# Rescheduling the score-maxima pieces, value placement and second-batch queries around the attention loop, with Pool work and TensorE fillers moved to match

A Trainium2 kernel in raw Bass, reviewed for correctness before it was run.

## The reference

~~~python
import numpy as np
import jax
import jax.numpy as jnp
def _softmax(x, axis=-1):
    return jax.nn.softmax(x, axis=axis)
def _gelu(x):
    return jax.nn.gelu(x, approximate=True)
def _silu(x):
    return jax.nn.silu(x)
def _sigmoid(x):
    return jax.nn.sigmoid(x)
def _layernorm(x, axis=-1, eps=1e-05):
    m = jnp.mean(x, axis=axis, keepdims=True)
    v = jnp.var(x, axis=axis, keepdims=True)
    return (x - m) / jnp.sqrt(v + eps)
def _scatter_add(tgt, idx, src, axis=0):
    return tgt.at[idx].add(src)
def _segment_sum(src, seg, n):
    return jax.ops.segment_sum(src, seg, n)
kernel_name = 'mk_flamingo_gated_d1_seqx_r8_79acd5'
def setup_inputs(seed: int=0):
    np.random.seed(seed)
    _w = jnp.asarray
    def _rec_inputs():
        import jax
        import jax.numpy as jnp
        _rk = jax.random.key(seed)
        x = -0.0002928 + 1 * jax.random.normal(jax.random.fold_in(_rk, 1), (2, 512, 128), jnp.float32)
        _lenS = 512 - jax.random.randint(jax.random.fold_in(_rk, 7), (2,), 0, max(1, 512 // 4) + 1, jnp.int32)
        _lenS2 = 154 - jax.random.randint(jax.random.fold_in(_rk, 8), (2,), 0, max(1, 154 // 4) + 1, jnp.int32)
        _ctx_1024P = jax.random.normal(jax.random.fold_in(_rk, 11), (2, 16, 128), jnp.float32)
        _ctx_1024c = jax.random.dirichlet(jax.random.fold_in(_rk, 511), 0.3 * jnp.ones((16,), jnp.float32), (2, 154))
        _ctx_1024t = jnp.einsum('bsk,bkd->bsd', _ctx_1024c, _ctx_1024P)
        _ctx_1024t = _ctx_1024t * jax.lax.rsqrt(jnp.mean(jnp.square(_ctx_1024t)) + 1e-12) * 0.953939
        ctx_1024 = -1.39393e-06 + 0.999914 * (_ctx_1024t + 0.3 * jax.random.normal(jax.random.fold_in(_rk, 611), (2, 154, 128), jnp.float32))
        _g = jax.random.normal(jax.random.fold_in(_rk, 9001), (2, 1), jnp.float32)
        _g = jnp.sign(_g) * jnp.maximum(jnp.abs(_g), 1.0) + (_g == 0) * 1.0
        g_xattn = _g[0]
        g_ffn = _g[1]
        return (x, ctx_1024, g_xattn, g_ffn)
    x, ctx_1024, g_xattn, g_ffn = _rec_inputs()
    def _L0_xattn_setup():
        import jax, jax.numpy as jnp
        import numpy as np
        EMBED_DIM = 128
        NUM_HEADS = 16
        HEAD_DIM = EMBED_DIM // NUM_HEADS
        key = jax.random.key(seed)
        ks = jax.random.split(key, 7)
        B, S, E = (2, 256, EMBED_DIM)
        scale = 1.0 / np.sqrt(E)
        return {'query': jax.random.normal(ks[0], (B, S, E), dtype=jnp.float32), 'key': jax.random.normal(ks[1], (B, S, E), dtype=jnp.float32), 'value': jax.random.normal(ks[2], (B, S, E), dtype=jnp.float32), 'Wq': jax.random.normal(ks[3], (E, E), dtype=jnp.float32) * scale, 'Wk': jax.random.normal(ks[4], (E, E), dtype=jnp.float32) * scale, 'Wv': jax.random.normal(ks[5], (E, E), dtype=jnp.float32) * scale, 'Wo': jax.random.normal(ks[6], (E, E), dtype=jnp.float32) * scale}
    _L0_xattn_all = _L0_xattn_setup()
    _L0_xattn_in = {k: v for k, v in _L0_xattn_all.items() if k in ('Wq', 'Wk', 'Wv', 'Wo')}
    del _L0_xattn_all
    def _L0_ffn_setup():
        import jax, jax.numpy as jnp
        import numpy as np
        DIM = 128
        N_EXPERTS = 8
        TOPK = 2
        CAPACITY_FACTOR = 1.25
        B, S = (2, 256)
        def _moe(x, Wr, W1, b1, W2, b2):
            Bsz, Sl, D = x.shape
            E = Wr.shape[1]
            T = Bsz * Sl
            capacity = max(1, int(T * CAPACITY_FACTOR / E))
            xt = x.reshape(T, D)
            probs_full = jax.nn.softmax(xt @ Wr, axis=-1)
            topv, topi = jax.lax.top_k(probs_full, TOPK)
            topv = topv / jnp.sum(topv, axis=-1, keepdims=True)
            onehot = jax.nn.one_hot(topi, E, dtype=x.dtype)
            rank = jnp.cumsum(onehot, axis=0)
            keep = (rank <= capacity).astype(x.dtype) * onehot
            w = jnp.einsum('tk,tke->te', topv, keep)
            h = jax.nn.gelu(jnp.einsum('td,edf->etf', xt, W1) + b1[:, None, :], approximate=False)
            y = jnp.einsum('etf,efd->etd', h, W2) + b2[:, None, :]
            out = jnp.einsum('te,etd->td', w, y)
            return out.reshape(Bsz, Sl, D)
        key = jax.random.key(seed)
        ks = jax.random.split(key, 6)
        D, E, F = (DIM, N_EXPERTS, 4 * DIM)
        x = jax.random.normal(ks[0], (B, S, D), dtype=jnp.float32)
        Wr = jax.random.normal(ks[1], (D, E), dtype=jnp.float32) * (1.0 / np.sqrt(D))
        W1 = jax.random.normal(ks[2], (E, D, F), dtype=jnp.float32) * (1.0 / np.sqrt(D))
        b1 = jnp.zeros((E, F), dtype=jnp.float32)
        W2 = jax.random.normal(ks[3], (E, F, D), dtype=jnp.float32) * (1.0 / np.sqrt(F))
        b2 = jnp.zeros((E, D), dtype=jnp.float32)
        return {'x': x, 'Wr': Wr, 'W1': W1, 'b1': b1, 'W2': W2, 'b2': b2}
    _L0_ffn_all = _L0_ffn_setup()
    _L0_ffn_in = {k: v for k, v in _L0_ffn_all.items() if k in ('Wr', 'W1', 'b1', 'W2', 'b2')}
    del _L0_ffn_all
    return {'x': x, 'ctx_1024': ctx_1024, 'g_xattn': g_xattn, 'g_ffn': g_ffn, 'L0_xattn_Wq': _L0_xattn_in['Wq'], 'L0_xattn_Wk': _L0_xattn_in['Wk'], 'L0_xattn_Wv': _L0_xattn_in['Wv'], 'L0_xattn_Wo': _L0_xattn_in['Wo'], 'L0_ffn_Wr': _L0_ffn_in['Wr'], 'L0_ffn_W1': _L0_ffn_in['W1'], 'L0_ffn_b1': _L0_ffn_in['b1'], 'L0_ffn_W2': _L0_ffn_in['W2'], 'L0_ffn_b2': _L0_ffn_in['b2']}
def reference(x, ctx_1024, g_xattn, g_ffn, L0_xattn_Wq, L0_xattn_Wk, L0_xattn_Wv, L0_xattn_Wo, L0_ffn_Wr, L0_ffn_W1, L0_ffn_b1, L0_ffn_W2, L0_ffn_b2):
    import jax
    import jax.numpy as jnp
    def _L0_xattn_ref(query, key, value, Wq, Wk, Wv, Wo):
        import jax, jax.numpy as jnp
        import numpy as np
        EMBED_DIM = 128
        NUM_HEADS = 16
        HEAD_DIM = EMBED_DIM // NUM_HEADS
        B, Sq, E = query.shape
        Sk = key.shape[1]
        H, D = (NUM_HEADS, HEAD_DIM)
        def split_heads(x, S):
            return x.reshape(B, S, H, D).transpose(0, 2, 1, 3)
        Q = split_heads(query @ Wq.T, Sq)
        K = split_heads(key @ Wk.T, Sk)
        V = split_heads(value @ Wv.T, Sk)
        scores = jnp.einsum('bhqd,bhkd->bhqk', Q, K) / jnp.sqrt(jnp.float32(D))
        causal = jnp.tril(jnp.ones((Sq, Sk), dtype=bool))
        scores = jnp.where(causal[None, None, :, :], scores, -jnp.inf)
        attn = jax.nn.softmax(scores, axis=-1)
        attn = jnp.nan_to_num(attn, nan=0.0)
        out = jnp.einsum('bhqk,bhkd->bhqd', attn, V)
        out = out.transpose(0, 2, 1, 3).reshape(B, Sq, E)
        return out @ Wo.T
    def _L0_ffn_ref(x, Wr, W1, b1, W2, b2):
        import jax, jax.numpy as jnp
        import numpy as np
        DIM = 128
        N_EXPERTS = 8
        TOPK = 2
        CAPACITY_FACTOR = 1.25
        B, S = (2, 256)
        def _moe(x, Wr, W1, b1, W2, b2):
            Bsz, Sl, D = x.shape
            E = Wr.shape[1]
            T = Bsz * Sl
            capacity = max(1, int(T * CAPACITY_FACTOR / E))
            xt = x.reshape(T, D)
            probs_full = jax.nn.softmax(xt @ Wr, axis=-1)
            topv, topi = jax.lax.top_k(probs_full, TOPK)
            topv = topv / jnp.sum(topv, axis=-1, keepdims=True)
            onehot = jax.nn.one_hot(topi, E, dtype=x.dtype)
            rank = jnp.cumsum(onehot, axis=0)
            keep = (rank <= capacity).astype(x.dtype) * onehot
            w = jnp.einsum('tk,tke->te', topv, keep)
            h = jax.nn.gelu(jnp.einsum('td,edf->etf', xt, W1) + b1[:, None, :], approximate=False)
            y = jnp.einsum('etf,efd->etd', h, W2) + b2[:, None, :]
            out = jnp.einsum('te,etd->td', w, y)
            return out.reshape(Bsz, Sl, D)
        return _moe(x, Wr, W1, b1, W2, b2)
    x = x + jnp.tanh(g_xattn[0]) * _L0_xattn_ref(_layernorm(x, axis=-1), ctx_1024, ctx_1024, L0_xattn_Wq, L0_xattn_Wk, L0_xattn_Wv, L0_xattn_Wo)
    x = x + jnp.tanh(g_ffn[0]) * _L0_ffn_ref(_layernorm(x, axis=-1), L0_ffn_Wr, L0_ffn_W1, L0_ffn_b1, L0_ffn_W2, L0_ffn_b2)
    return x
_drawn_inputs = setup_inputs
def setup_inputs(seed=0):
    import zlib
    import numpy as np
    out = dict(_drawn_inputs(seed))
    spreads = {'L0_ffn_b1': (0.0, 0.1), 'L0_ffn_b2': (0.0, 0.1)}
    factors = {}
    for name, (base, spread) in spreads.items():
        noise = np.random.default_rng([zlib.crc32(name.encode()), seed]).standard_normal(out[name].shape)
        drawn = base * np.exp(spread * noise) if base else spread * noise
        out[name] = jnp.asarray(drawn.astype(out[name].dtype))
    for name, factor in factors.items():
        out[name] = (out[name] * factor).astype(out[name].dtype)
    return out
~~~

## The kernel before

This version passed the check below.

Parts that the change does not touch are left out, as marked.

~~~python
from contextlib import ExitStack
import concourse.bass as bass
from concourse import mybir
F32 = mybir.dt.float32
F32R = mybir.dt.float32r
BF16 = mybir.dt.bfloat16
F16 = mybir.dt.float16
U32 = mybir.dt.uint32
ALU = mybir.AluOpType
ACT = mybir.ActivationFunctionType
AX = mybir.AxisListType
P = 128
B, S, D = 2, 512, 128
C = 154
H, HD = 16, 8
T = B * S
NT = T // P
QT = S // P
C1 = C - P
CP = P + 32
Q1 = S - P
E, F = 8, 512
FC = F // P
TOPK = 2
CAP = max(1, int(T * 1.25 / E))
SLOTS = TOPK * CAP
ST = -(-SLOTS // P)
STORED = E - 2
PLACES = (E * SLOTS // P + 1) * P
LAST = SLOTS - (ST - 1) * P
ROW = 132
SCALE = float(HD) ** -0.5
NEG = -1e30
EPS = 1e-5
FAR = 8192.0
NG = 4 * B
VW = 32
ONES_AT = (2 * HD, HD + 1)
SPLIT_FIRST = 4
ON_CHIP = 2
PRODUCTS = ((0, 0), (0, 1), (1, 0))
HALF = P // 2
HH = H // 2
# ... lines 44 to 47 left out
def build(nc, x, ctxT, gx, gf, wqT, wkT, wvT, woT, wr, w1, b1T, w2, b2T, out):
    with ExitStack() as stack:
        def sb(name, shape, dt=F32):
            return stack.enter_context(nc.sbuf_tensor(name, shape, dt))
        def psum(name, shape, dt=F32):
            return stack.enter_context(nc.psum_tensor(name, shape, dt))
        def sem(name):
            return stack.enter_context(nc.semaphore(name))
        slots = nc.dram_tensor("slots", (PLACES, ROW), F32, kind="Internal").ap()
        results = nc.dram_tensor("results", (TOPK * T, D), F32, kind="Internal").ap()
        X = sb("X", [P, NT, D])
        CT = sb("CT", [P, B, P + 4 * 32])
        WQ, WK, WV, WO = (sb(n, [P, D]) for n in ("WQ", "WK", "WV", "WO"))
        WR = sb("WR", [P, E])
# ... lines 62 to 65 left out
        G = sb("G", [P, 2])
# ... lines 67 to 127 left out
        WOT = wo_wr[:, 0:D]
        WRC = wo_wr[:, D:D + E]
        WOR = sb("WOR", [P, E])
# ... lines 131 to 207 left out
        pack_ready, ones_laid = sem("pack_ready"), sem("ones_laid")
        sc_full, sc_free, pv_done = sem("sc_full"), sem("sc_free"), sem("pv_done")
        masked = sem("masked")
        oT_ready = sem("oT_ready")
# ... lines 212 to 234 left out
        out_d = out.rearrange("(n p) d -> p n d", p=P)
        res_d = results.rearrange("(g p n) d -> p g n d", g=TOPK, p=P)
        NPIECES = 4
        blocks = ((0, QT), (QT, NT))
        HALVES = ((QT, QT + 2), (QT + 2, NT))
        BESIDE = [(5, 0, 0), (6, 0, 2)]
        BEHIND = [(5, 0, 1), (6, 0, 3)]
        ROUTER = {2: "weights", 3: 0, 4: 1}
        FOLD = (3, 5, 7, 9)
        FIRST_HEADS = 2
        maxima_todo = [(b, qt, *pieces_of_half(b, qt)[n], P if qt == 0 else C)
                       for b in range(B) for n in range(3) for qt in range(QT) if pieces_of_half(b, qt)[n]]
        maxima_first = maxima_todo[:4]
        shares = ((1, 1, 1, 1, 0), (1, 1, 1, 1, 0), (1, 1, 0, 0, 1), (0, 1, 1, 0, 1), (1, 1, 1, 0, 1), (0, 1, 0, 0, 0))
        def maxima_at(g, n):
            if g >= len(shares):
                return []
            before = len(maxima_first) + sum(sum(x) for x in shares[:g]) + sum(shares[g][:n])
            return maxima_todo[before:before + shares[g][n]]
        homes = []
        block = stack.enter_context(nc.Block())
        @block.sync
        def _(sp):
            sp.dma_start(X[:, 0:QT, :], x_d[:, 0:QT, :]).then_inc(x_in[0], 16)
            sp.dma_start(CT[:, :, 0:C], ctxT[:, :, 0:C]).then_inc(ctx_in, 16)
            sp.dma_start(CT[:, :, C:CP], ctxT[:, :, 0:CP - C]).then_inc(ctx_in, 16)
# ... lines 261 to 275 left out
            for e in range(E):
                if 2 <= e < SPLIT_FIRST:
                    sp.wait_ge(w_split, e - 1)
                if e == SPLIT_FIRST:
                    sp.wait_ge(pv_done, NG - 1)
                if e == SPLIT_FIRST + 2:
                    sp.wait_ge(pv_done, NG)
                sp.dma_start(w1_whole(e), w1[e]).then_inc(w_in[e], 16)
# ... lines 284 to 286 left out
            for e in (ON_CHIP, *range(ON_CHIP), *range(ON_CHIP + 1, E)):
                r = slice(0, ROW) if e >= ON_CHIP else slice(D, ROW)
                sp.dma_start(xs[:, e, :, r], slots[e * SLOTS:e * SLOTS + ST * P, r].rearrange(
                    "(n p) r -> p n r", p=P)).then_inc(xs_in[e], 16)
# ... lines 291 to 300 left out
        def _(pool):
# ... lines 302 to 311 left out
            step(pool.memset(head_mask[:, :, :], 1.0))
            step(pool.affine_select(out=identf[:, :], in_=identf[:, :], compare_op=ALU.not_equal, fill=1.0,
                                    base=0, pattern=[[-1, P]], channel_multiplier=1))
            step(pool.affine_select(out=head_mask[:, :, :], in_=head_mask[:, :, :], compare_op=ALU.is_ge,
                                    fill=0.0, base=0, pattern=[[-HD, 4], [-32, 4]], channel_multiplier=1))
            step(pool.affine_select(out=head_mask[:, :, :], in_=head_mask[:, :, :], compare_op=ALU.is_ge,
                                    fill=0.0, base=HD - 1, pattern=[[HD, 4], [32, 4]], channel_multiplier=-1))
            pool.tensor_tensor(half_mask[:, :, :], head_mask[:, :, 0:2], head_mask[:, :, 2:4],
                               ALU.add).then_inc(consts1, 1)
            step(pool.memset(minus_raw[:, :, :], 0.0))
            step(pool.affine_select(out=minus_raw[:, :, :], in_=minus_raw[:, :, :], compare_op=ALU.not_equal,
                                    fill=-1.0, base=-3 * HD, pattern=[[-32, 4], [-1, 2]],
                                    channel_multiplier=1))
            def packing(dst, part_of):
                for pair, part in enumerate(part_of):
                    m = dst[:, part, :, :, pair, :].rearrange("p i (j a) d -> p i j a d", a=2)
                    last = pool.affine_select(out=m, in_=m, compare_op=ALU.not_equal, fill=1.0, base=0,
                                              pattern=[[-HD, 4], [-32, 2], [-HALF, 2], [-1, HD]],
                                              channel_multiplier=1)
                return last
            def root(tiles, n):
                pool.wait_ge(var_ready, n)
                nc.gpsimd.tensor_tensor(rstd[:, slice(*tiles)], mean_var[:, slice(*tiles), 1],
                                        half[:, slice(*tiles)], ALU.pow).then_inc(rstd_ready, 1)
            step(pool.memset(mask_q[:, :, :], 0.0))
            pool.affine_select(out=mask_q[:, :, :], in_=mask_q[:, :, :], compare_op=ALU.is_ge, fill=NEG,
                               base=0, pattern=[[0, 4], [-1, P]], channel_multiplier=1)
            pool.tensor_copy(identr[:, :], identf[:, :])
            pool.tensor_copy(identb[:, :], identf[:, :]).then_inc(consts2, 1)
            step(pool.memset(block_mask[:, :], 1.0))
            step(pool.affine_select(out=block_mask[:, :], in_=block_mask[:, :], compare_op=ALU.is_ge,
                                    fill=0.0, base=0, pattern=[[-32, 4]], channel_multiplier=1))
            step(pool.affine_select(out=block_mask[:, :], in_=block_mask[:, :], compare_op=ALU.is_ge,
                                    fill=0.0, base=31, pattern=[[32, 4]], channel_multiplier=-1))
            root((0, QT), 1)
            pool.wait_ge(cleared, 1)
            packing(pack_k, [kp for kp, qp in PRODUCTS]).then_inc(pack_ready, 1)
            root((QT, NT), 2)
            packing(pack_q, [qp for kp, qp in PRODUCTS]).then_inc(pack_ready, 1)
            def keys_for_max(b, h0):
                pool.tensor_tensor(kTr[:, b, h0:HH],
                                   kT_part[:, 0, b, 0:C].unsqueeze(1).to_broadcast([P, HH - h0, C]),
                                   half_mask[:, :, :].rearrange("p i j -> p (i j)")[:, h0:HH].unsqueeze(2)
                                   .to_broadcast([P, HH - h0, C]), ALU.mult).then_inc(kTr_ready, 1)
            pool.wait_ge(ctx_in, 32)
            for b in range(B):
                pool.tensor_copy(CT[:, b, CP:P + 4 * 32].rearrange("p (j k) -> p j k", k=32),
# ... lines 359 to 362 left out
            for j in range(4):
                m = mask_k1[32 * j:32 * j + 32, :]
                step(pool.affine_select(out=m, in_=m, compare_op=ALU.is_ge, fill=NEG, base=0,
                                        pattern=[[1, 32]], channel_multiplier=-1))
            pool.memset(ones[:, :], 1.0).then_inc(consts3, 1)
# ... lines 368 to 385 left out
            def later_keys(g):
                pool.wait_ge(sc_free, 3 * g + 3)
                m = p0[:, g % 2, :, 0:P]
                pool.affine_select(out=m, in_=m, compare_op=ALU.is_ge, fill=0.0, base=0,
# ... lines 390 to 393 left out
            pool.wait_ge(upto_cleared, 1)
            pool.affine_select(out=upto[:, :], in_=upto[:, :], compare_op=ALU.is_ge, fill=0.0,
                               base=0, pattern=[[1, P]], channel_multiplier=-1)
            pool.iota(expert_no[:, :], pattern=[[1, E]], base=0, channel_multiplier=0,
# ... lines 398 to 409 left out
            pool.iota(rows[:, :, D], pattern=[[1, NT]], base=0, channel_multiplier=NT,
                      allow_small_or_imprecise_dtypes=True).then_inc(consts3, 1)
            def split_weights(n):
                e = n // 2
                pool.wait_ge(w_in[e], 32)
# ... lines 415 to 419 left out
            def send(k, t, choices=range(TOPK)):
                pool.wait_ge(slot_ready, k + 1)
                pool.wait_ge(ediff_ready, k + 1)
                pool.wait_ge(rows_ready, 1 if k == 0 else 2 + t - QT)
                for c in (TOPK * t + n for n in choices):
                    nc.gpsimd.indirect_dma_start(
                        out=slots, out_offset=bass.IndirectOffsetOnAxis(ap=slot_of[:, c:c + 1], axis=0),
                        in_=rows[:, t, :], in_offset=None,
                        bounds_check=E * SLOTS - 1, oob_is_err=False).then_inc(sent, 16)
            for g in range(NG):
                if g == NG - 1:
                    root(blocks[0], 3)
                if g:
                    later_keys(g)
                if g < SPLIT_FIRST:
                    split_weights(2 * g)
                    split_weights(2 * g + 1)
                if g == SPLIT_FIRST:
                    pool.wait_ge(pool_step, steps[0])
                    pool.iota(token_row, pattern=[[1, NT], [NT, P]], base=0, channel_multiplier=0,
                              allow_small_or_imprecise_dtypes=True).then_inc(token_ready, 1)
            pool.wait_ge(laid, 16 * (1 + TOPK))
            pool.wait_ge(consts3, 2)
            for t in range(QT - 1):
                send(0, t)
            send(0, QT - 1, range(TOPK - 1))
            root(blocks[1], 4)
            send(0, QT - 1, range(TOPK - 1, TOPK))
            for t in range(QT, NT):
                send(1, t)
            for e in range(STORED):
                pool.wait_ge(index_ready, 1 if e <= ON_CHIP else 2)
                pool.wait_ge(y_ready, e + 1)
                for n in range(ST):
                    m = P if n < ST - 1 else LAST
                    nc.gpsimd.indirect_dma_start(
                        out=results, out_offset=bass.IndirectOffsetOnAxis(ap=result_of[0:m, e, n:n + 1], axis=0),
# ... lines 457 to 459 left out
        def _(act):
# ... lines 461 to 469 left out
            def turned_rows(b):
                act.wait_ge(xnT_ps, b + 1)
                act.activation(xnT[:, b, :], sc[:, b, :], ACT.Copy).then_inc(xnT_ready, 1)
            def high_queries(b):
                act.wait_ge(q_ps, b + 1)
                act.activation(qT[:, 0, b, :], (sc[:, 2, :], av[:, :])[b], ACT.Copy).then_inc(q_high, 1)
            turned_rows(0)
            high_queries(0)
            act.wait_ge(minus_ready, 1)
            for i in range(4):
                act.wait_ge(k_packed_ps, i + 1)
                act.activation(k_pack[:, i], (sc1, av)[i % 2][:, 0:B * CP].rearrange("p (b k) -> p b k", b=B),
                               ACT.Identity, bias=minus_one[:, :]).then_inc(k_packed, 1)
            def place_values():
                act.wait_ge(kv_ps, 2)
                act.wait_ge(zeroed, 1)
                act.activation(v0[:, :, :, 0:HD],
                               av[:, 0:B * D].rearrange("p (b h d) -> p b h d", b=B, h=H),
                               ACT.Copy).then_inc(v_ready, 1)
                for j in range(4):
                    q = slice(32 * j, 32 * j + C1)
                    last_keys = av[q, B * D:2 * B * D].rearrange("p (b j i d) -> p b j i d", b=B, j=4, i=4)
                    act.activation(v1[q, :, :, j, 0:HD], last_keys[:, :, j], ACT.Copy).then_inc(v_ready, 1)
            turned_rows(1)
            def pack(g):
                act.wait_ge(q_packed_ps, g + 1)
                act.activation(q_pack[:, g % 4, g // 4, :], sc1[:, :], ACT.Copy).then_inc(q_packed, 1)
            act.wait_ge(k_packed, 4)
            pack(0)
            def high_weights(e):
                act.wait_ge(w_in[e], 32)
                act.activation(w1_part[:, e, 0], w1_whole(e), ACT.Copy)
                act.activation(w2_part(e)[:, 0], w2_whole(e), ACT.Copy).then_inc(w_high, 1)
            def copy_values(pair):
                act.wait_ge(pv_done, 2 * pair + 2)
                if pair >= 2:
                    act.wait_ge(q_packed_ps, NG)
                act.activation(oT[:, pair % 2, :], av[:, :], ACT.Copy).then_inc(oT_ready, 1)
            def exp_of_difference(k):
                tiles = slice(*blocks[k])
                act.wait_ge(diff_ready, k + 1)
                act.wait_ge(consts3, 2)
                act.activation(rows[:, tiles, D + 1], diff[:, tiles], ACT.Exp).then_inc(ediff_ready, 1)
            for g in range(NG):
                t = g % 2
                if g >= 2:
                    act.wait_ge(pv_done, g - 1)
                act.wait_ge(sc_full, 3 * g + 1)
                act.activation(p0[:, t, 0:2, :], sc[:, 0:2, :], ACT.Exp, scale=SCALE).then_inc(sc_free, 1)
                act.wait_ge(sc_full, 3 * g + 3)
                act.activation(p1[:, t, :], sc1[:, 0:Q1], ACT.Exp, scale=SCALE).then_inc(sc_free, 1)
                act.activation(p0[:, t, 2:4, :], sc[:, 2:4, :], ACT.Exp, scale=SCALE).then_inc(sc_free, 1)
                if g == 0:
                    place_values()
                if g + 1 < NG:
                    pack(g + 1)
                if g == 0:
                    high_queries(1)
                if g == 1:
                    act.wait_ge(small_in, 64)
                    act.activation(gate[:, :], G[:, :], ACT.Tanh).then_inc(gate_ready, 1)
                if g >= 2 and g % 2 == 0:
                    copy_values(g // 2 - 1)
                if g == NG - 1:
                    exp_of_difference(0)
            def normalised(tiles):
                act.wait_ge(shift_ready, 1)
                for t in range(*tiles):
                    act.activation(rows[:, t, 0:D], x1[:, t, :], ACT.Identity, bias=shift[:, t:t + 1],
                                   scale=rstd[:, t:t + 1]).then_inc(rows_ready, 1)
# ... lines 540 to 544 left out
            copy_values(NG // 2 - 1)
            for e in range(SPLIT_FIRST, E):
                high_weights(e)
            exp_of_difference(1)
            for pair in HALVES:
                normalised(pair)
                high_of_rows(*pair)
            def high_rows(e):
                act.wait_ge(xsT_ps, e + 1)
# ... lines 554 to 556 left out
            def add_bias(e):
                act.wait_ge(yT_ps, e + 1)
                if e >= 2:
                    act.wait_ge(y_ps, e - 1)
                act.activation(yT[:, e % 2, 0:SLOTS], (sc1, av)[e % 2][:, 0:SLOTS], ACT.Identity,
                               bias=B2[:, e:e + 1]).then_inc(yT_ready, 1)
            act.activation(gelu_first[:, :], G[:, 0:1], ACT.Gelu)
# ... lines 564 to 597 left out
        def _(pe):
            uses, full, in_scores = [0], [0], [0]
            occupied = [0, 0]
            def bank():
                n = uses[0] % 2
                uses[0] += 1
# ... lines 604 to 608 left out
                return turn[n]
            def bank_of_scores(n):
                full[0] += 1
                in_scores[0] = full[0]
                homes.append(sc[:, n, :])
                return sc[:, n, :]
            def fill(ps, n):
                for _ in range(n):
                    pe.matmul(ps, identb[:, :], mask_q[:, :, :].rearrange("p h k -> p (h k)"), start=True, stop=True,
# ... lines 618 to 630 left out
            pe.matmul(sc1[:, 0:B * CP], WK[:, :], CT[:, :, 0:CP], start=True, stop=True).then_inc(kv_ps, 1)
            def queries(b):
                pe.wait_ge(xnT_ready, b + 1)
                if b:
                    pe.wait_ge(v_ready, 5)
                pe.matmul((sc[:, 2, :], av[:, :])[b], WQ[:, :], xnT[:, b, :], start=True,
                          stop=True).then_inc(q_ps, 1)
            def turn_rows(b):
# ... lines 639 to 644 left out
            pe.wait_ge(consts2, 1)
            fill(sc[:, 3, :], 6)
            turn_rows(0)
            fill(sc[:, 3, :], 4)
            queries(0)
            pe.wait_ge(kT_split, 1)
            pe.wait_ge(pack_ready, 1)
            def pack_keys(i):
                if i >= 2:
                    pe.wait_ge(k_packed, i - 1)
                for part in range(2):
                    mm = pe.matmul((sc1, av)[i % 2][:, 0:B * CP],
                                   pack_k[:, part, i].rearrange("p j s d -> p (j s d)"),
                                   kT_part[:, part].rearrange("p b k -> p (b k)"), start=(part == 0),
                                   stop=(part == 1))
                mm.then_inc(k_packed_ps, 1)
            use_of = {}
            def maxima(todo, places=None):
                for b, qt, h0, nh, keys in todo:
                    pair = [bank_of_scores(n) for n in places] if places else [bank() for _ in range(2)]
                    outs = [ps[:, 0:nh * keys].rearrange("p (h k) -> p h k", h=nh) for ps in pair]
                    for i in range(h0 // 2, (h0 + nh - 1) // 2 + 1):
                        use_of["maxima", 4 * b + i] = full[0]
                    for a, o in enumerate(outs):
                        r = slice(HALF * a, HALF * a + HALF)
                        mm = pe.matmul(o, qT[r, 0, b, qt * P:qt * P + P], kTr[r, b, h0:h0 + nh, 0:keys],
                                       start=True, stop=(qt >= 2), skip_group_check=True)
                        if qt >= 2:
                            mm.then_inc(turn_full, 1)
                    for o in outs:
                        if qt == 0:
                            pe.matmul(o, identb[:, :], mask_q[:, 0:nh, :], start=False, stop=True,
                                      skip_group_check=True).then_inc(turn_full, 1)
                        if qt == 1:
                            pe.matmul(o[:, :, P:C], identb[:, :], mask_q[:, 0:nh, 0:C1], start=False,
                                      stop=True, skip_group_check=True).then_inc(turn_full, 1)
            def pack_dims(b, i, ps):
                for part in range(2):
                    pe.matmul(ps, pack_q[:, part, i].rearrange("p j s d -> p (j s d)"), qT[:, part, b, :],
                              start=(part == 0), stop=False, skip_group_check=True)
            def pack_maxima(i, ps):
                for t in range(QT):
# ... lines 687 to 690 left out
            def scores(g):
                b, i = divmod(g, 4)
                pe.wait_ge(q_packed, g + 1)
                if g:
                    pe.wait_ge(sc_free, 3 * g)
                else:
                    pe.wait_ge(xnT_ready, 2)
                pe.wait_ge(turn_free, in_scores[0])
# ... lines 699 to 710 left out
            def values(g):
                b, i = divmod(g, 4)
                if g and g % 2 == 0:
                    pe.wait_ge(oT_ready, g // 2)
                pe.wait_ge(sc_free, 3 * g + 3)
                pe.wait_ge(masked, g + 1)
                for j in range(4):
# ... lines 718 to 721 left out
            def last_values(g):
                b, i = divmod(g, 4)
                at = 4 * VW * i - HD * (i % 2)
                pe.matmul(av[:, P:S], v1[:, b].rearrange("p i j d -> p (i j d)")[:, at:at + 4 * VW], p1[:, g % 2, :],
                          start=False, stop=True, skip_group_check=True).then_inc(pv_done, 1)
            def fold_parts(pair):
                pe.wait_ge(oT_ready, pair + 1)
                ps = bank()
                for t in range(QT):
# ... lines 731 to 733 left out
            def post(k, n):
                tiles = range(*blocks[k])
                here = range(len(tiles))
                if n == 0:
                    pe.wait_ge(turn_free, use_of["fold", tiles[0] // QT * 2 + 1])
                    ps = bank()
                    for c, t in zip(here, tiles):
                        mm = pe.transpose(ps[:, c * P:c * P + P],
                                          attn[:, t % QT].rearrange("p n d -> p (n d)"), identf[:, :])
                if n == 1:
                    pe.wait_ge(turn_free, use_of[0, k])
                    pe.wait_ge(router_ready, 2 + k)
                    ps = bank()
# ... lines 747 to 750 left out
                if n == 2:
                    pe.wait_ge(turn_free, use_of[0, k])
                    pe.wait_ge(wo_in, 32)
                    ps = bank()
# ... lines 755 to 778 left out
                mm.then_inc(turn_full, 1)
                use_of[n, k] = full[0]
            def router(part):
                ps = bank()
                if part == "weights":
                    pe.wait_ge(wo_in, 32)
# ... lines 785 to 787 left out
                    mm = pe.matmul(ps[:, D:D + E], centre[:, :], WR[:, :], start=True, stop=True,
                                   skip_group_check=True)
                else:
                    pe.wait_ge(router_ready, 1)
                    for t in range(QT):
                        mm = pe.matmul(ps[:, t * E:t * E + E], xnT[:, part, t * P:t * P + P], WRC, start=(t == 0),
                                       stop=True, skip_group_check=True)
                    if part == 0:
                        mm = pe.matmul(ps[:, QT * E:QT * E + E], WOT, WRC, start=False, stop=True,
                                       skip_group_check=True)
                mm.then_inc(turn_full, 1)
            def pack(g):
                b, i = divmod(g, 4)
                if g:
                    pe.wait_ge(sc_free, 3 * g - 1)
                pack_dims(b, i, sc1[:, :])
                pe.wait_ge(turn_free, use_of["maxima", g])
                pack_maxima(i, sc1).then_inc(q_packed_ps, 1)
            def project_values():
                pe.wait_ge(wv_in, 16)
                pe.wait_ge(ctx_rep, B)
                pe.wait_ge(k_packed, 4)
                for b in range(B):
                    pe.matmul(av[:, b * D:b * D + D], CT[:, b, 0:P], WV[:, :], start=(b == 0), stop=True,
                              skip_group_check=True)
                for b in range(B):
                    mm = pe.matmul(av[:, (B + b) * D:(B + b) * D + D], CT[:, b, P:P + 128], WV[:, :],
                                   start=False, stop=True, skip_group_check=True)
                mm.then_inc(kv_ps, 1)
# ... lines 817 to 819 left out
            pe.wait_ge(q_high, 1)
            maxima(maxima_first[0:1])
            pack_keys(1)
            maxima(maxima_first[1:2], (0, 3))
            pack_keys(2)
            maxima(maxima_first[2:3])
            pack_keys(3)
            turn_rows(1)
            pe.wait_ge(turn_free, in_scores[0])
            maxima(maxima_first[3:4], (0, 3))
            project_values()
            pe.wait_ge(pack_ready, 2)
            pe.wait_ge(q_ready, 1)
            pack(0)
            pe.wait_ge(consts3, 1)
            for g in range(NG + 2):
                if g < NG:
                    scores(g)
                if g % 4 == 0 and g < NG:
                    pe.wait_ge(k_ready, g // 4 + 1)
                if g < NG:
                    last_scores(g)
                if g == 0:
                    pe.wait_ge(kTr_ready, 1)
                if g == 2:
                    pe.wait_ge(kTr_ready, 2)
                    pe.wait_ge(q_high, 2)
                if g == NG + 1:
                    pe.wait_ge(sc_free, 3 * NG)
                    fill(sc[:, 0, :], 4)
                if g in FOLD:
                    fold_parts(FOLD.index(g))
                maxima(maxima_at(g, 0))
                if g == 1:
                    pe.wait_ge(q_ready, 2)
                    pe.wait_ge(ones_laid, 1)
                if 1 <= g <= NG:
                    values(g - 1)
                    last_values(g - 1)
                if maxima_at(g, 1):
                    pe.wait_ge(sc_free, 3 * g + 1)
                    maxima(maxima_at(g, 1), (0, 1))
                for when, k, n in BESIDE:
                    if when == g:
                        post(k, n)
                maxima(maxima_at(g, 2))
                if maxima_at(g, 3):
                    pe.wait_ge(sc_free, 3 * g + 3)
                    maxima(maxima_at(g, 3), (2, 3))
                if g + 1 < NG:
                    pack(g + 1)
                if g == 0:
                    queries(1)
                maxima(maxima_at(g, 4))
                for when, k, n in BEHIND:
                    if when == g:
                        post(k, n)
                if g in ROUTER:
                    router(ROUTER[g])
            def gather_on_chip(e, k):
                ps = gathered(e)
                pe.wait_ge(sel_ready, 1 if k == 0 else e + 2)
                if k == 0:
                    pe.wait_ge(sc_free, 3 * NG)
                    pe.wait_ge(oT_ready, NG // 2)
                for part, ready in enumerate((rows_high, rows_split)):
                    for t in range(*blocks[k]):
                        pe.wait_ge(ready, 1 if k == 0 else 2 + (t - QT) // 2)
                        mm = pe.matmul(ps, rows_part[:, part, t, :], sel(e, t), start=(t == part == 0),
                                       stop=(t == NT - 1 and part == 1), skip_group_check=True)
                if k:
                    mm.then_inc(xsT_ps, 1)
            pe.wait_ge(sc_free, 3 * NG)
            fill(sc[:, 0, :], 4)
            post(1, 0)
            fill(sc[:, 0, :], 4)
            post(1, 1)
            post(1, 2)
            gather_on_chip(0, 0)
            gather_on_chip(1, 0)
            post(1, 3)
            fill(sc[:, 0, :], 16)
            def gather(e):
                ps = turn[e % 2]
                pe.wait_ge(xs_in[e], 16)
                if e < ON_CHIP + 2:
                    pe.wait_ge(turn_free, full[0])
                else:
                    pe.wait_ge(xsT_ready, e - 1)
                for n in range(ST):
                    m = P if n < ST - 1 else LAST
                    mm = pe.transpose(ps[:, n * P:n * P + m], xs[0:m, e, n, 0:D], identf[0:m, 0:m])
                mm.then_inc(xsT_ps, 1)
            def up(e, finished=None, then_gather=None):
                if e < SPLIT_FIRST:
                    pe.wait_ge(w_split, e + 1)
                else:
                    pe.wait_ge(w_late_split, e - SPLIT_FIRST + 1)
                pe.wait_ge(xsT_ready, e + 1)
                if e == 0:
                    pe.wait_ge(sc_free, 3 * NG)
                for c in range(FC):
                    if e:
# ... lines 923 to 994 left out
        def _(dve):
            steps, uses, norms = [0], [0], [0]
            def step(ins):
                steps[0] += 1
                ins.then_inc(vec_step, 1)
                dve.wait_ge(vec_step, steps[0])
            def bank():
                uses[0] += 1
                dve.wait_ge(turn_full, uses[0])
# ... lines 1004 to 1013 left out
            def layernorm(tiles, src, dst, ready):
# ... lines 1015 to 1019 left out
                last.then_inc(ready, 1)
            def maxima(todo):
                for b, qt, h0, nh, keys in todo:
                    for a in range(2):
                        ps = bank()
                        dve.tensor_reduce(top[:, qt, h0:h0 + nh, a, 3 * HD],
                                          ps[:, 0:nh * keys].rearrange("p (h k) -> p h k", h=nh),
                                          AX.X, ALU.max).then_inc(turn_free, 1)
            def normalise(pair):
                ps = bank()[:, :].rearrange("p (n d) -> p n d", d=VW)
                step(dve.reciprocal(inv[:, pair], ps[:, :, 2 * HD:2 * HD + 2]))
# ... lines 1031 to 1139 left out
            def place(k):
                t0, t1 = blocks[k]
                cols = slice(TOPK * t0, TOPK * t1)
                ps = bank()
                dve.tensor_tensor(picked[:, cols, :],
                                  ps[:, 0:(t1 - t0) * TOPK * E].rearrange("p (c e) -> p c e", e=E),
# ... lines 1146 to 1166 left out
            dve.tensor_tensor(kTr[:, 0, 0:FIRST_HEADS],
                              kT_part[:, 0, 0, 0:C].unsqueeze(1).to_broadcast([P, FIRST_HEADS, C]),
                              half_mask[:, :, :].rearrange("p i j -> p (i j)")[:, 0:FIRST_HEADS].unsqueeze(2)
                              .to_broadcast([P, FIRST_HEADS, C]), ALU.mult).then_inc(kTr_first, 1)
            layernorm((QT, NT), X, xn, xn_ready)
            def low_queries(b):
                dve.wait_ge(q_high, b + 1)
                dve.tensor_tensor(qT[:, 1, b, :], (sc[:, 2, :], av[:, :])[b], qT[:, 0, b, :],
                                  ALU.subtract).then_inc(q_ready, 1)
            dve.wait_ge(zeroed, 2)
            maxima(maxima_first[0:2])
            low_queries(0)
            maxima(maxima_first[2:4])
            def after(k, n):
                if n == 0:
                    copy_turned(attnT, k)
                if n == 1:
                    choose(k)
                if n == 2:
                    residual(k)
                if n == 3:
                    place(k)
            for g in range(NG + 2):
                if g in FOLD:
                    normalise(FOLD.index(g))
                maxima(maxima_at(g, 0))
                if g == 1:
                    low_queries(1)
                maxima(maxima_at(g, 1))
                for when, k, n in BESIDE:
                    if when == g:
                        after(k, n)
                for n in (2, 3, 4):
                    maxima(maxima_at(g, n))
                for when, k, n in BEHIND:
                    if when == g:
                        after(k, n)
                if g == NG - 2:
                    layernorm(blocks[0], x1, rows, rows_ready)
                    scale_difference(0)
                if g == NG - 1:
                    select_rows(0, slice(0, ON_CHIP))
                if g == 1:
                    dve.wait_ge(rstd_ready, 2)
                    dve.tensor_tensor(std[:, :], mean_var[:, :, 1], rstd[:, :], ALU.mult)
                    dve.tensor_scalar(centre[:, :], identf[:, :], -1.0 / D, None, ALU.add).then_inc(centre_ready, 1)
# ... lines 1213 to 1224 left out
            select_rows(1, slice(0, 1))
            for n, pair in enumerate(HALVES):
                low_of_rows(1 + n, *pair)
            def results_and_weights(batch):
                for e in range(batch.start, batch.stop):
# ... lines 1230 to 1244 left out
            def results_out(e):
                dve.wait_ge(y_ps, e + 1)
                dve.wait_ge(weights_ready, 1 if e <= ON_CHIP else 2)
                if 2 <= e < STORED:
                    dve.wait_ge(back[e % 2], 16 * ST * (e // 2))
# ... lines 1250 to 1267 left out
            def low_weights(e):
                dve.wait_ge(w_high, e - SPLIT_FIRST + 1)
                dve.tensor_tensor(w1_part[:, e, 1], w1_whole(e), w1_part[:, e, 0], ALU.subtract)
                dve.tensor_tensor(w2_part(e)[:, 1], w2_whole(e), w2_part(e)[:, 0],
# ... lines 1272 to 1333 left out
def kernel(x, ctx_1024, g_xattn, g_ffn, L0_xattn_Wq, L0_xattn_Wk, L0_xattn_Wv, L0_xattn_Wo,
# ... lines 1335 to 1356 left out
    for name, a in arrays.items():
        arrays[name] = a = np.ascontiguousarray(a)
        args.append(nc.dram_tensor(name, a.shape, mybir.dt.from_np(a.dtype), kind="ExternalInput").ap())
    out = nc.dram_tensor("out", (T, D), F32, kind="ExternalOutput").ap()
# ... lines 1361 to 1364 left out
~~~

## The change

The change starts more of the row-maxima work before the attention loop: six pieces instead of four, with named positions for the rest. ACT places the values earlier, so the batch-1 queries can be projected before the loop. Pool takes its first root earlier and its weight splits one trip later. Filler matmuls into the value bank keep TensorE busy in trips 5 and 6, and each maxima piece claims its second bank only when it needs it.

~~~diff
--- before.py
+++ after.py
@@ -243,10 +243,11 @@
         FOLD = (3, 5, 7, 9)
         FIRST_HEADS = 2
         maxima_todo = [(b, qt, *pieces_of_half(b, qt)[n], P if qt == 0 else C)
                        for b in range(B) for n in range(3) for qt in range(QT) if pieces_of_half(b, qt)[n]]
-        maxima_first = maxima_todo[:4]
-        shares = ((1, 1, 1, 1, 0), (1, 1, 1, 1, 0), (1, 1, 0, 0, 1), (0, 1, 1, 0, 1), (1, 1, 1, 0, 1), (0, 1, 0, 0, 0))
+        maxima_first = maxima_todo[:6]
+        AT_ONCE, BESIDE_EXP, BEHIND_VALUES, BEFORE_PACK, BEHIND_PACK = range(5)
+        shares = ((1, 0, 0, 1, 1), (1, 1, 1, 0, 1), (1, 0, 1, 0, 1), (0, 0, 1, 0, 1), (0, 0, 1, 1, 1), (0, 0, 1, 0, 1))
         def maxima_at(g, n):
             if g >= len(shares):
                 return []
             before = len(maxima_first) + sum(sum(x) for x in shares[:g]) + sum(shares[g][:n])
@@ -337,14 +338,14 @@
             pool.affine_select(out=mask_q[:, :, :], in_=mask_q[:, :, :], compare_op=ALU.is_ge, fill=NEG,
                                base=0, pattern=[[0, 4], [-1, P]], channel_multiplier=1)
             pool.tensor_copy(identr[:, :], identf[:, :])
             pool.tensor_copy(identb[:, :], identf[:, :]).then_inc(consts2, 1)
+            root((0, QT), 1)
             step(pool.memset(block_mask[:, :], 1.0))
             step(pool.affine_select(out=block_mask[:, :], in_=block_mask[:, :], compare_op=ALU.is_ge,
                                     fill=0.0, base=0, pattern=[[-32, 4]], channel_multiplier=1))
             step(pool.affine_select(out=block_mask[:, :], in_=block_mask[:, :], compare_op=ALU.is_ge,
                                     fill=0.0, base=31, pattern=[[32, 4]], channel_multiplier=-1))
-            root((0, QT), 1)
             pool.wait_ge(cleared, 1)
             packing(pack_k, [kp for kp, qp in PRODUCTS]).then_inc(pack_ready, 1)
             root((QT, NT), 2)
             packing(pack_q, [qp for kp, qp in PRODUCTS]).then_inc(pack_ready, 1)
@@ -430,12 +431,12 @@
                 if g == NG - 1:
                     root(blocks[0], 3)
                 if g:
                     later_keys(g)
-                if g < SPLIT_FIRST:
-                    split_weights(2 * g)
-                    split_weights(2 * g + 1)
-                if g == SPLIT_FIRST:
+                if 1 <= g <= SPLIT_FIRST:
+                    split_weights(2 * g - 2)
+                    split_weights(2 * g - 1)
+                if g == SPLIT_FIRST + 1:
                     pool.wait_ge(pool_step, steps[0])
                     pool.iota(token_row, pattern=[[1, NT], [NT, P]], base=0, channel_multiplier=0,
                               allow_small_or_imprecise_dtypes=True).then_inc(token_ready, 1)
             pool.wait_ge(laid, 16 * (1 + TOPK))
@@ -493,8 +494,9 @@
             turned_rows(1)
             def pack(g):
                 act.wait_ge(q_packed_ps, g + 1)
                 act.activation(q_pack[:, g % 4, g // 4, :], sc1[:, :], ACT.Copy).then_inc(q_packed, 1)
+            place_values()
             act.wait_ge(k_packed, 4)
             pack(0)
             def high_weights(e):
                 act.wait_ge(w_in[e], 32)
@@ -519,13 +521,11 @@
                 act.wait_ge(sc_full, 3 * g + 3)
                 act.activation(p1[:, t, :], sc1[:, 0:Q1], ACT.Exp, scale=SCALE).then_inc(sc_free, 1)
                 act.activation(p0[:, t, 2:4, :], sc[:, 2:4, :], ACT.Exp, scale=SCALE).then_inc(sc_free, 1)
                 if g == 0:
-                    place_values()
+                    high_queries(1)
                 if g + 1 < NG:
                     pack(g + 1)
-                if g == 0:
-                    high_queries(1)
                 if g == 1:
                     act.wait_ge(small_in, 64)
                     act.activation(gate[:, :], G[:, :], ACT.Tanh).then_inc(gate_ready, 1)
                 if g >= 2 and g % 2 == 0:
@@ -660,18 +660,20 @@
                 mm.then_inc(k_packed_ps, 1)
             use_of = {}
             def maxima(todo, places=None):
                 for b, qt, h0, nh, keys in todo:
-                    pair = [bank_of_scores(n) for n in places] if places else [bank() for _ in range(2)]
-                    outs = [ps[:, 0:nh * keys].rearrange("p (h k) -> p h k", h=nh) for ps in pair]
-                    for i in range(h0 // 2, (h0 + nh - 1) // 2 + 1):
-                        use_of["maxima", 4 * b + i] = full[0]
-                    for a, o in enumerate(outs):
+                    outs = []
+                    for a in range(2):
                         r = slice(HALF * a, HALF * a + HALF)
+                        ps = bank_of_scores(places[a]) if places else bank()
+                        o = ps[:, 0:nh * keys].rearrange("p (h k) -> p h k", h=nh)
+                        outs.append(o)
                         mm = pe.matmul(o, qT[r, 0, b, qt * P:qt * P + P], kTr[r, b, h0:h0 + nh, 0:keys],
                                        start=True, stop=(qt >= 2), skip_group_check=True)
                         if qt >= 2:
                             mm.then_inc(turn_full, 1)
+                    for i in range(h0 // 2, (h0 + nh - 1) // 2 + 1):
+                        use_of["maxima", 4 * b + i] = full[0]
                     for o in outs:
                         if qt == 0:
                             pe.matmul(o, identb[:, :], mask_q[:, 0:nh, :], start=False, stop=True,
                                       skip_group_check=True).then_inc(turn_full, 1)
@@ -800,8 +802,10 @@
                 b, i = divmod(g, 4)
                 if g:
                     pe.wait_ge(sc_free, 3 * g - 1)
                 pack_dims(b, i, sc1[:, :])
+                if g == 0:
+                    maxima(maxima_first[4:5])
                 pe.wait_ge(turn_free, use_of["maxima", g])
                 pack_maxima(i, sc1).then_inc(q_packed_ps, 1)
             def project_values():
                 pe.wait_ge(wv_in, 16)
@@ -830,48 +834,51 @@
             project_values()
             pe.wait_ge(pack_ready, 2)
             pe.wait_ge(q_ready, 1)
             pack(0)
+            queries(1)
+            pe.wait_ge(kTr_ready, 1)
+            maxima(maxima_first[5:6])
             pe.wait_ge(consts3, 1)
             for g in range(NG + 2):
                 if g < NG:
                     scores(g)
                 if g % 4 == 0 and g < NG:
                     pe.wait_ge(k_ready, g // 4 + 1)
                 if g < NG:
                     last_scores(g)
-                if g == 0:
-                    pe.wait_ge(kTr_ready, 1)
-                if g == 2:
+                if g == 1:
                     pe.wait_ge(kTr_ready, 2)
                     pe.wait_ge(q_high, 2)
                 if g == NG + 1:
                     pe.wait_ge(sc_free, 3 * NG)
                     fill(sc[:, 0, :], 4)
                 if g in FOLD:
                     fold_parts(FOLD.index(g))
-                maxima(maxima_at(g, 0))
+                maxima(maxima_at(g, AT_ONCE))
+                if maxima_at(g, BESIDE_EXP):
+                    pe.wait_ge(sc_free, 3 * g + 1)
+                    maxima(maxima_at(g, BESIDE_EXP), (0, 1))
+                if g == 5:
+                    fill(av[:, :], 3)
+                if g == 6:
+                    add_zeros(av[:, :], 4)
                 if g == 1:
                     pe.wait_ge(q_ready, 2)
                     pe.wait_ge(ones_laid, 1)
                 if 1 <= g <= NG:
                     values(g - 1)
                     last_values(g - 1)
-                if maxima_at(g, 1):
-                    pe.wait_ge(sc_free, 3 * g + 1)
-                    maxima(maxima_at(g, 1), (0, 1))
+                if maxima_at(g, BEHIND_VALUES):
+                    pe.wait_ge(sc_free, 3 * g + 3)
+                    maxima(maxima_at(g, BEHIND_VALUES), (2, 3))
                 for when, k, n in BESIDE:
                     if when == g:
                         post(k, n)
-                maxima(maxima_at(g, 2))
-                if maxima_at(g, 3):
-                    pe.wait_ge(sc_free, 3 * g + 3)
-                    maxima(maxima_at(g, 3), (2, 3))
+                maxima(maxima_at(g, BEFORE_PACK))
                 if g + 1 < NG:
                     pack(g + 1)
-                if g == 0:
-                    queries(1)
-                maxima(maxima_at(g, 4))
+                maxima(maxima_at(g, BEHIND_PACK))
                 for when, k, n in BEHIND:
                     if when == g:
                         post(k, n)
                 if g in ROUTER:
@@ -1175,9 +1182,9 @@
                                   ALU.subtract).then_inc(q_ready, 1)
             dve.wait_ge(zeroed, 2)
             maxima(maxima_first[0:2])
             low_queries(0)
-            maxima(maxima_first[2:4])
+            maxima(maxima_first[2:6])
             def after(k, n):
                 if n == 0:
                     copy_turned(attnT, k)
                 if n == 1:
@@ -1188,17 +1195,18 @@
                     place(k)
             for g in range(NG + 2):
                 if g in FOLD:
                     normalise(FOLD.index(g))
-                maxima(maxima_at(g, 0))
-                if g == 1:
-                    low_queries(1)
-                maxima(maxima_at(g, 1))
+                maxima(maxima_at(g, AT_ONCE))
+                maxima(maxima_at(g, BESIDE_EXP))
+                maxima(maxima_at(g, BEHIND_VALUES))
                 for when, k, n in BESIDE:
                     if when == g:
                         after(k, n)
-                for n in (2, 3, 4):
-                    maxima(maxima_at(g, n))
+                maxima(maxima_at(g, BEFORE_PACK))
+                if g == 0:
+                    low_queries(1)
+                maxima(maxima_at(g, BEHIND_PACK))
                 for when, k, n in BEHIND:
                     if when == g:
                         after(k, n)
                 if g == NG - 2:
~~~

## The check

The check is the build for the chip, then a run in the instruction-level simulator with its race detector on. The run must end, and the outputs must be finite and agree with the reference within bounds. The ways it can end:

A. it passes
B. a data race: two accesses to the same memory (SBUF, PSUM or DRAM) that nothing orders, a PSUM bank conflict among them
C. a semaphore race: a wait that different increments can meet, or an increment or clear that is not ordered with a wait and can change what the wait sees
D. deadlock or hang: instructions wait on each other for ever, whether the build finds the cycle, the simulator stops, or the run times out
E. NaN or inf turns up in an output or on the way
F. wrong values: finite, but they differ from the reference by more than the check allows
G. a read of memory that was never written or still holds another tile's data, or an access out of bounds
H. the build refuses the kernel: no space, an operand or instruction that the hardware rules do not allow, or a check of the builder such as low-precision accumulation
I. the chip stops the program with an error

## The review, before the run

**Piece counts.** The old shares give 4+19 = 23 pieces. The new ones give 6+3+4+3+2+3+2 = 23. That fits batch 0 with 3 pieces × 4 query tiles and batch 1 with 11. Pieces 0–3 are batch 0, heads 0–1 of each half. Pieces 4–7 start at head 2, and pieces 8–11 finish the half.

Each `pack(g)` still follows the pieces it needs:
- `pack(1)` follows piece 7 and `pack(2)` follows piece 11.
- `pack(4)` follows piece 15, `pack(5)` follows piece 19 and `pack(7)` follows piece 22.

**Bank order between TensorE and DVE.** Both sides now run fold, AT_ONCE, BESIDE_EXP, BEHIND_VALUES, BESIDE posts, BEFORE_PACK, BEHIND_PACK, BEHIND posts. `homes` is still appended in use order. Claiming the second bank after the first matmul leaves the `turn_full` order unchanged.

**Score banks.** BESIDE_EXP waits `sc_free` 3g+1 before using banks 0 and 1. BEHIND_VALUES waits 3g+3 before using banks 2 and 3. `scores` still waits `turn_free` against `in_scores[0]`. Safe.

**The `av` bank.**
- `project_values` writes it after `k_packed` 4.
- `place_values` reads it after `kv_ps` 2.
- `queries(1)` overwrites it after `v_ready` 5 (1+4 increments).
- ACT and DVE read it, and `values(0)` waits `q_ready` 2.
- `fill(av[:, :], 3)` at g=5 precedes the `oT_ready` wait in `values(4)`. However, `fold_parts(1)` in the same trip has already waited `oT_ready` 2, so pair 1 has been copied out.
- `add_zeros` at g=6 falls between `values(4)` and `values(5)`, and `copy_values(2)` waits `pv_done` 6. Its definition is not visible. It must already exist, and must accumulate without a start flag.

**Deadlock.** From other engines, ACT's `place_values` needs only `project_values`, which needs nothing later from ACT. `queries(1)` needs `turned_rows(1)` and `place_values`, both before ACT's `pack(0)`. ACT's `high_queries(1)` needs `q_ps` 2, issued before the loop. DVE's `low_queries(1)` comes after piece 7, so TensorE's `pack(1)` is not held behind it. No cycle found.

**Pool.** `split_weights` still covers n = 0..7. The `token_row` iota moves to g=5, which is below NG=8. The earlier root waits only on `var_ready`.

**`kTr`, the place of least trust.** DVE writes `kTr[:, 0, 0:FIRST_HEADS]`, which is heads 0 and 1, and signals `kTr_first`. Pool's `keys_for_max` writes `kTr[:, b, h0:HH]` and signals `kTr_ready`. For batch 0 that covers heads 2–7.

Previously TensorE waited `kTr_ready` 1 at g=0 before any piece beyond the first four. Now `pack(0)` contains `if g == 0: maxima(maxima_first[4:5])`. That piece is batch 0, query tile 0, starting at head 2. Its matmul reads `kTr[r, b, h0:h0 + nh, 0:keys]`, which is Pool's share. The wait `pe.wait_ge(kTr_ready, 1)` comes only after `pack(0)` and `queries(1)`, so it protects piece 5 and not piece 4.

Other waits could only cover the read by chance, so these were checked:
- `pack_ready` 2 is signalled in Pool's program before `keys_for_max` is even defined.
- `ctx_rep` 2 comes from Pool's CT copies. The visible order puts them at the start of the stretch that would hold the call, so they do not show the multiply finished.
- `q_ready` 1 comes from DVE, and `k_packed` 4 comes from ACT.
- `turn_free` reports DVE reductions.
- `consts3` is waited later still.

No visible wait orders Pool's multiply before this read. The Trainium skill's architecture overview says the engines run independent streams and synchronise only through semaphores, so likely timing does not supply the order. The race detector should report a Pool write against a TensorE read of `kTr`. If Pool is late in simulated time, the same fault could appear first as an unwritten read.

**Numerics.** The arithmetic is unchanged apart from ordering and zeros added into `av`.

Chances: A 0.13, B 0.68, C 0.01, D 0.03, E 0.02, F 0.02, G 0.07, H 0.03, I 0.01.

Forecast: B

## The result

The version failed with a data race.

~~~text
RaceCondition: Single-core race (core 0)
READ(shared) without proper synchronization with prior op WRITE(shared) which is Pool instruction #35, but this READ is only synchronized with Pool instructions through #34.
Prior Instruction I-176 :  PL TensorTensor wait:S[kT_split]>=1 out=[dt.float32r@shared_set+308:[[5952, 128], [1, 924]]] in=[dt.float32r@kT_part_set:[[640, 128], [0, 6], [1, 154]], dt.float32@half_mask_set+2:[[8, 128], [1, 6], [0, 154]]] op=AluOpType.mult  update:S[kTr_ready]++1
Current Instruction I-792 :  PE Matmult wait:S[turn_free]>=5 out=[dt.float32@turn0_set:[[512, 128], [1, 512]]] in=[dt.float32r@shared_set+308:[[5952, 64], [154, 4], [1, 128]], dt.float32r@q_all_set:[[2048, 64], [1, 128]]] start_tensor_calc=True stop_tensor_calc=False tile_size=(64, 128) tile_position=(0, 0) 
~~~

## The repair

A later version passed the same check. Against the failing version:

~~~diff
--- before.py
+++ after.py
@@ -798,18 +798,19 @@
                         mm = pe.matmul(ps[:, QT * E:QT * E + E], WOT, WRC, start=False, stop=True,
                                        skip_group_check=True)
                 mm.then_inc(turn_full, 1)
             def pack(g):
                 b, i = divmod(g, 4)
                 if g:
                     pe.wait_ge(sc_free, 3 * g - 1)
                 pack_dims(b, i, sc1[:, :])
                 if g == 0:
+                    pe.wait_ge(kTr_ready, 1)
                     maxima(maxima_first[4:5])
                 pe.wait_ge(turn_free, use_of["maxima", g])
                 pack_maxima(i, sc1).then_inc(q_packed_ps, 1)
             def project_values():
                 pe.wait_ge(wv_in, 16)
                 pe.wait_ge(ctx_rep, B)
                 pe.wait_ge(k_packed, 4)
                 for b in range(B):
                     pe.matmul(av[:, b * D:b * D + D], CT[:, b, 0:P], WV[:, :], start=(b == 0), stop=True,
@@ -830,19 +831,18 @@
             pack_keys(3)
             turn_rows(1)
             pe.wait_ge(turn_free, in_scores[0])
             maxima(maxima_first[3:4], (0, 3))
             project_values()
             pe.wait_ge(pack_ready, 2)
             pe.wait_ge(q_ready, 1)
             pack(0)
             queries(1)
-            pe.wait_ge(kTr_ready, 1)
             maxima(maxima_first[5:6])
             pe.wait_ge(consts3, 1)
             for g in range(NG + 2):
                 if g < NG:
                     scores(g)
                 if g % 4 == 0 and g < NG:
                     pe.wait_ge(k_ready, g // 4 + 1)
                 if g < NG:
                     last_scores(g)
~~~

## Which parts matter

Each of these was run through the same check:

- only the part of the repair at lines 807 to 807 (from `maxima(maxima_first[4:5])`) of the failing version: passed the check
- only the part of the repair at lines 839 to 839 (from `pe.wait_ge(kTr_ready, 1)`) of the failing version: failed with a data race, as before

## Why

**The fault.** `pack(g)` gained two lines: `if g == 0:` and `maxima(maxima_first[4:5])`. That piece reads `kTr[r, b, h0:h0 + nh, 0:keys]` for heads that Pool writes. In TensorE's visible program the first wait for that write, `pe.wait_ge(kTr_ready, 1)`, stood later, after `pack(0)` and `queries(1)`.

**Who writes `kTr`.** For batch 0 there are two writers. DVE writes heads `0:FIRST_HEADS`, that is 0 and 1, and increments `kTr_first`. Pool's `keys_for_max` writes the rest up to `HH` = 8 and increments `kTr_ready`. The first four pieces take only heads 0 and 1, so they do not read Pool's share.

**Reading the message.** The Pool instruction writes from element 308 a run of 924. With C = 154 keys per head, 308 = 2 × 154 and 924 = 6 × 154, which is heads 2 to 7 of batch 0. Its update is `S[kTr_ready]++1`.

The TensorE read also starts at 308, with `[154, 4], [1, 128]` on 64 partitions. That is heads 2 to 5 with 128 keys in the first half of the partitions. The 128 keys and `stop_tensor_calc=False` belong to query tile 0. This is the first matmul of piece 4.

The wait `S[turn_free]>=5` agrees with a count of claims. Pieces 0 to 3 make eight. Pieces 0 and 2 use the turn banks, so the last earlier user of `turn0` is claim 5. That wait reports a DVE reduction and does not cover Pool's multiply.

The detector says TensorE is ordered with Pool through #34, while the multiply is #35. TensorE's earlier waits reach exactly one Pool instruction short. Some lines of Pool's program are left out, so which instruction is #34 is not settled. The `ctx_rep` copies are a candidate, since `project_values` waits `pe.wait_ge(ctx_rep, B)`.

**Why the earlier version passed.** There `maxima_first` held four pieces. The fifth ran as the first piece of trip 0, just after `if g == 0:` and `pe.wait_ge(kTr_ready, 1)`. The change moved both the piece and the wait ahead of the loop, but moved the piece further.

**The repair.** The added `pe.wait_ge(kTr_ready, 1)` directly before `maxima(maxima_first[4:5])` removes the race. The increment sits on Pool's multiply itself, so the wait is met only once that write is complete. It is a real ordering and does not merely quiet the check. TensorE's waits run in program order, so it also covers piece 5 and the later batch-0 pieces.

The removed line before `maxima(maxima_first[5:6])` is only tidying. The run with the addition alone passed, so keeping both waits does no harm. The run with the removal alone failed with a data race, as before.

**Not in question.** The run with the addition alone left every other part of the change as it was and passed. The new shares, the earlier `place_values` and `queries(1)`, the Pool moves and the fillers therefore needed no change to pass.

## On a chip

It could do harm on a chip: if TensorE reaches the piece before Pool's multiply has landed, the row maxima are taken over whatever those bytes held before. This rests on the code, which has no wait between the two, and on the Trainium skill's architecture overview, which says engines run in parallel and synchronise only through semaphores. Whether real timing would open that gap, and how far wrong maxima would move the output, is not shown.

## The review in hindsight

The review was right in letter and cause. The deciding step was to split `kTr` by writer, heads 0 and 1 from DVE and the rest from Pool. It then placed the new `maxima(maxima_first[4:5])` against `pe.wait_ge(kTr_ready, 1)` in TensorE's program order: "so it protects piece 5 and not piece 4."

It then went through other waits that could have covered the read by accident. The tool's "only synchronized with Pool instructions through #34" bears this out: some wait did reach far into Pool's program, one instruction short.

Its fallback, that the fault might appear first "as an unwritten read", did not come about. It had been offered only as a lesser chance.

## What to carry to other kernels

When work is moved earlier in one engine's program, list the waits that stood before it in the old order and check that each still stands before it in the new place. Where one buffer is filled by two engines under two semaphores, work out which slice each moved read takes and which semaphore covers that slice. A wait on an earlier instruction of the producing engine does not cover a later one: here the order reached the Pool instruction directly before the write and the race remained.
